# A change to a kernel

A Trainium2 kernel in raw Bass. Each change is traced through the code before it is run; then its result is given, and at the end why.

## The inputs

From the reference program:

~~~python
kernel_name = 'mk_macaron_d1_jaxref_r8_7475c8'
~~~

The reference program's inputs, by name, type and shape:

~~~text
L0_attn_x: float32 [2, 512, 256]
L0_attn_Wq: float32 [256, 128]
L0_attn_Wk: float32 [256, 128]
L0_attn_Wkg1: float32 [256, 16]
L0_attn_Wkg2: float32 [16, 128]
L0_attn_bkg2: float32 [128]
L0_attn_Wv: float32 [256, 256]
L0_attn_Wg: float32 [256, 256]
L0_attn_bg: float32 [256]
L0_attn_Wo: float32 [256, 256]
L0_attn_ln1_w: float32 [256]
L0_attn_ln2_w: float32 [256]
L0_attn_W1: float32 [256, 704]
L0_attn_W3: float32 [256, 704]
L0_attn_W2: float32 [704, 256]
L0_ffn_weight: float32 [256, 256]
L0_ffn_bias: float32 [256]
~~~

## The kernel

This version passes the check below. Parts that the changes do not touch are left out, as marked.

~~~python
from collections import Counter
from contextlib import ExitStack
import numpy as np
import concourse.bass as bass
from concourse import mybir
F32 = mybir.dt.float32
BF16 = mybir.dt.bfloat16
F16 = mybir.dt.float16
ALU = mybir.AluOpType
ACT = mybir.ActivationFunctionType
AX = mybir.AxisListType
P = 128
B, L, D = 2, 512, 256
KC = D // P
H = 16
KD = D // 2 // H
HD = D // H
RANK = 16
HID = 704
FULL = HID // P
LAST = HID - FULL * P
OCT = P // H
QMAX = 127.0
OFFSET = 1536.0
ROUND = 12582912.0 + 0x6600
EPS = 1e-5
NORMALIZER = 16.0
KSCALE = float(D // H) ** -0.5
TABLES = {"exp": "natural_log_exp_and_others", "silu": "silu_and_others"}
TILES = B * L // P
UNITS = [(0, 0, 1), (0, 1, 1), (0, 2, 2), (1, 0, 2), (1, 2, 1), (1, 3, 1)]
NU = len(UNITS)
WIDEST = P * max(count for _, _, count in UNITS)
def whole(block):
    return block.bitcast(F16).rearrange("p (n two) -> p n two", two=2)[:, :, 0]
def batch(u):
    return UNITS[u][0]
def count(u):
    return UNITS[u][2]
def width(u):
    return P * UNITS[u][2]
def first_tile(u):
    b, first, _ = UNITS[u]
    return b * (L // P) + first
def tiles_of(u):
    return first_tile(u), first_tile(u) + count(u)
def tiles(u):
    return slice(*tiles_of(u))
def tokens(u):
    return slice(P * first_tile(u), P * first_tile(u) + width(u))
def own(u):
    _, first, _ = UNITS[u]
    return slice(P * first, P * first + width(u))
ORDER = (0, 2, 4, 6, 1, 3, 5, 7)
GROUP = 4
NG = HD // GROUP
JOINED = [512 // width(u) for u in range(NU)]
SCANS = [HD // n for n in JOINED]
CONTINUED = [u for u in range(NU) if UNITS[u][1]]
SHARED = {5: 0}
BIG = 4000.0
PAIRS = 3
def stages(text):
    return [tuple(int(w) if w.isdigit() else w for w in stage.split()) for stage in text.split(",")]
STAGES = {
    "sync": stages(
        "x 0, x 1, x 2, wload kg, x 3, wload wv, x 4, wload wkq, x 5, wload wgo, wload w13, wload w2, load 0 0, "
        "load 0 2, load 0 4, load 0 6, load 0 1, load 0 3, load 0 5, load 0 7, load 1 0, load 1 2, load 1 4, load "
        "1 6, load 1 1, load 1 3, load 1 5, load 1 7, load 2 0, load 2 2, load 2 4, load 2 6, load 2 1, load 2 3, "
        "load 2 5, load 2 7, load 3 0, load 3 2, load 3 4, load 3 6, load 3 1, load 3 3, load 3 5, load 3 7, load "
        "4 0, load 4 2, load 4 4, load 4 6, load 4 1, load 4 3, load 4 5, load 4 7, load 5 0, load 5 2, load 5 4, "
        "load 5 6, load 5 1, load 5 3, load 5 5, load 5 7, store 0, store 1, store 2, store 3, store 4, store 5"),
    "gpsimd": stages(
        "bias, xb 0, xb 1, xb 2, xb 3, xs 1 0, nbz, wvc, xs 1 1, xs 1 2, nm 0, xb 4, xs 1 3, xs 1 4, nm 1, decay "
        "0, xb 5, kv 0 0, kv 0 2, kv 0 4, kv 0 6, xs 1 5, kv 0 1, nrs 3, kv 0 3, kv 0 5, nm 2, nm 3, decay 1, kv "
        "0 7, nrs 4, kv 1 0, kv 1 2, kv 1 4, kv 1 6, kv 1 1, kv 1 3, kv 1 5, kv 1 7, nm 4, decay 2, kv 2 0, kv 2 "
        "2, kv 2 4, kv 2 6, mrs 0, nrs 5, kv 2 1, kv 2 3, nm 5, skip 0, kv 2 5, kv 2 7, kv 3 0, kv 3 2, decay 3, "
        "kv 3 4, mrs 1, kv 3 6, kv 3 1, kv 3 3, kv 3 5, kv 3 7, kv 4 0, mrs 2, kv 4 2, kv 4 4, kv 4 6, kv 4 1, kv "
        "4 3, kv 4 5, kv 4 7, decay 4, kv 5 0, kv 5 2, kv 5 4, skip 1, skip 2, kv 5 6, kv 5 1, decay 5, kv 5 3, "
        "kv 5 5, kv 5 7, x2b 0, mrs 3, mrs 4, x2b 1, x2b 2, skip 3, mrs 5, skip 4, skip 5, xs 2 0, xs 2 1, xs 2 "
        "2, x2b 3, x2b 4, xs 2 3, x2b 5, xs 2 4, xs 2 5"),
    "vector": stages(
        "consts, stats 1 0, stats 1 1, wmax, wround, wqT, amax 1 0, amax 1 1, stats 1 2, stats 1 3, vsum, ffn 1 "
        "0, stats 1 4, moments 0, amax 1 2, norm1 0, amax 1 3, ffn 1 1, stats 1 5, moments 1, ffn 1 2, amax 1 4, "
        "norm1 1, moments 2, ffn 1 3, norm1 2, amax 1 5, ffn 1 4, moments 3, scan 0 0, moments 4, scan 0 1, qs 0 "
        "0, qs 0 1, scan 0 2, scan 0 3, qs 0 2, qs 0 3, ffn 1 5, carry 1 0, og 0, scan 1 0, scan 1 1, on 0, qs 1 "
        "0, qs 1 1, carry 1 1, res 0, scan 1 2, scan 1 3, qs 1 2, qs 1 3, moments 5, carry 2 0, og 1, scan 2 0, "
        "scan 2 1, on 1, scan 2 2, scan 2 3, res 1, qs 2 0, qs 2 1, carry 2 1, hid 0 0, scan 2 4, hid 0 1, scan 2 "
        "5, hid 0 2, scan 2 6, scan 2 7, qs 2 2, qs 2 3, x2 0, scan 3 0, scan 3 1, stats 2 0, og 2, on 2, qs 3 0, "
        "hid 1 0, scan 3 2, res 2, scan 3 3, hid 1 1, scan 3 4, scan 3 5, scan 3 6, qs 3 1, hid 1 2, scan 3 7, qs "
        "3 2, qs 3 3, carry 4 0, scan 4 0, x2 1, hid 2 0, carry 4 1, scan 4 1, og 3, qs 4 0, scan 4 2, hid 2 1, "
        "on 3, hid 2 2, scan 4 3, res 3, carry 5 0, carry 5 1, qs 4 1, qs 4 2, qs 4 3, stats 2 1, scan 5 0, scan "
        "5 1, og 4, x2 2, amax 2 0, on 4, stats 2 2, qs 5 0, qs 5 1, scan 5 2, res 4, hid 3 0, scan 5 3, hid 3 1, "
        "qs 5 2, qs 5 3, hid 3 2, amax 2 1, amax 2 2, og 5, on 5, x2 3, res 5, hid 4 0, hid 4 1, hid 4 2, stats 2 "
        "3, x2 4, hid 5 0, hid 5 1, stats 2 4, ffn 2 0, hid 5 2, amax 2 3, amax 2 4, ffn 2 1, x2 5, stats 2 5, "
        "ffn 2 2, amax 2 5, ffn 2 3, ffn 2 4, ffn 2 5"),
    "scalar": stages(
        "cen 1 0, cen 1 1, wround, wdiag, round 1 0, round 1 1, wqT, hws, xqT 1 0, xqT 1 1, cen 1 2, cen 1 3, cen "
        "1 4, gw, nrs 0, round 1 2, xnT 1 0, xqT 1 2, v 0, round 1 3, nrs 1, z 0, xqT 1 3, round 1 4, k 0, xnT 1 "
        "1, cen 1 5, xqT 1 4, nrs 2, k 1, z 1, v 1, a 0, xnT 1 2, table silu, g 0, g 1, g 2, round 1 5, xin 0, "
        "norm1 3, v 2, xqT 1 5, xnT 1 3, table exp, a 1, osq 0, z 2, xin 1, rstd 0, k 2, norm1 4, xin 2, xnT 1 4, "
        "k 3, z 3, sq 0, v 3, a 2, v 4, osq 1, k 4, norm2 0, z 4, rstd 1, table silu, g 3, norm1 5, xnT 2 0, g 4, "
        "silu 0 0, xnT 1 5, sq 1, xin 3, silu 0 1, silu 0 2, xin 4, table exp, a 3, v 5, k 5, norm2 1, z 5, osq "
        "2, xnT 2 1, rstd 2, table silu, silu 1 0, silu 1 1, sq 2, norm2 2, g 5, xnT 2 2, silu 1 2, silu 2 0, "
        "table exp, a 4, osq 3, table silu, silu 2 1, table exp, rstd 3, table silu, silu 2 2, table exp, a 5, "
        "cen 2 0, sq 3, norm2 3, osq 4, xin 5, xnT 2 3, cen 2 1, rstd 4, table silu, silu 3 0, sq 4, cen 2 2, "
        "norm2 4, silu 3 1, silu 3 2, osq 5, xnT 2 4, round 2 0, round 2 1, table exp, rstd 5, sq 5, table silu, "
        "silu 4 0, round 2 2, norm2 5, silu 4 1, silu 4 2, xnT 2 5, cen 2 3, xqT 2 0, xqT 2 1, silu 5 0, silu 5 "
        "1, silu 5 2, cen 2 4, round 2 3, xqT 2 2, round 2 4, cen 2 5, xqT 2 3, xqT 2 4, round 2 5, xqT 2 5"),
    "tensor": stages(
        "warm0 14, wquant, wscale, xqT 1 0, xqT 1 1, ffn 1 0, warm 5, gatew, warm 5, xnT 1 0, ffn 1 1, xqT 1 2, v "
        "0, ffn 1 2, kz 0, xqT 1 3, warm 8, xnT 1 1, ffn 1 3, q 0, xqT 1 4, kz 1, q 1, ffn 1 4, v 1, xnT 1 2, g "
        "0, g 1, g 2, v 2, xqT 1 5, xnT 1 3, kz 2, ffn 1 5, sum 0 0, sum 0 1, q 2, var 0, kz 3, wo 0, xnT 1 4, v "
        "3, sum 1 0, v 4, kz 4, sum 1 1, g 3, var 1, q 3, xnT 2 0, wo 1, g 4, xnT 1 5, up 0 0, up 0 1, up 0 2, v "
        "5, kz 5, down 0 0, down 0 1, down 0 2, sum 2 0, sum 2 1, q 4, xnT 2 1, var 2, up 1 0, wo 2, up 1 1, g 5, "
        "down 1 0, down 1 1, xnT 2 2, up 1 2, up 2 0, down 1 2, sum 3 0, sum 3 1, up 2 1, var 3, up 2 2, wo 3, q "
        "5, down 2 0, down 2 1, sum 4 0, sum 4 1, xnT 2 3, down 2 2, var 4, up 3 0, wo 4, up 3 1, up 3 2, sum 5 "
        "0, sum 5 1, xnT 2 4, down 3 0, var 5, down 3 1, down 3 2, wo 5, up 4 0, up 4 1, up 4 2, xnT 2 5, down 4 "
        "0, down 4 1, xqT 2 0, xqT 2 1, down 4 2, up 5 0, up 5 1, ffn 2 0, up 5 2, down 5 0, xqT 2 2, ffn 2 1, "
        "down 5 1, down 5 2, ffn 2 2, xqT 2 3, xqT 2 4, ffn 2 3, ffn 2 4, xqT 2 5, ffn 2 5"),
}
ROTATING = (4, 5, 6, 7)
DECAY_BANK, Q_BANK, O_BANK = 0, 1, 3
def keys_of(s):
    if s[0] in ("sum", "q", "warm", "warm0"):
        return []
    if s[0] == "wquant":
        return [("wqT", k) for k in range(KC)]
    if s[0] == "wscale":
        return [("ws",)]
    if s[0] == "up":
        return [("upa", *s[1:]), ("upb", *s[1:])]
    if s[0] == "down":
        return [("x2", s[1])]
    return [s]
def bank_plan():
# ... lines 137 to 140 left out
    for at, s in enumerate(STAGES["tensor"]):
        def idle():
            return min((number for number in ROTATING if number not in held), key=used.get)
        if s[0] == "warm":
            plan[("warm", at)] = (idle(), 0, last.get(idle()))
        for key in keys_of(s):
            n += 1
            if key not in plan:
# ... lines 149 to 151 left out
                last[number] = key
                held.add(number)
            left[key] -= 1
            used[plan[key][0]] = n
            if not left[key]:
                held.discard(plan[key][0])
    return plan
PLAN = bank_plan()
def macaron_block(nc, x, w_ffn, small, gate, w_v, w_kq, w_go, w_up, w_down, out):
    ctx = ExitStack()
    with ctx:
        def sb(name, shape, dt=F32):
            return ctx.enter_context(nc.sbuf_tensor(name, shape, dt))
        def sem(name):
            return ctx.enter_context(nc.semaphore(name))
        x_in = sb("x_in", [P, TILES, D])
        x1 = sb("x1", [P, TILES, D])
        xin = sb("xin", [P, TILES, D])
        cen = sb("cen", [P, TILES, D])
        xqT = sb("xqT", [P, KC, B * L], BF16)
        xT = sb("xT", [P, KC, B * L])
        k_sb = sb("k_sb", [P, B * L])
        v_sb = sb("v_sb", [P, 2 * B * L])
        lg = sb("lg", [P, 2, WIDEST])
        rl = sb("rl", [P, 2, WIDEST])
        gs = sb("gs", [P, 2 * B * L])
        gl = sb("gl", [P, 2, WIDEST])
        gl_first = sb("gl_first", [P, 2])
        first = sb("first", [P, 2])
        kv = sb("kv", [P, sum(HD * width(u) for u in range(NU) if u not in SHARED)])
        qs = sb("qs", [P, 2, OCT * WIDEST])
        osq = sb("osq", [P, 2, 2 * WIDEST])
        og = sb("og", [P, 2, 2 * WIDEST])
        sil = sb("sil", [P, 2, 2 * WIDEST])
        hid = sb("hid", [P, 2, FULL * WIDEST])
        hid_last = sb("hid_last", [P, 2, WIDEST])
        wv = sb("wv", [P, KC, D])
        wkq = sb("wkq", [P, 2, KC, P])
        wgo = sb("wgo", [P, 4, D])
        gw = sb("gw", [P, KC, P])
        wup = sb("wup", [P, KC, 2 * HID])
        w2 = sb("w2", [P, FULL + 1, D])
        vsum = sb("vsum", [P, KC * H])
        ident = sb("ident", [P, P])
        ident16 = sb("ident16", [P, P], F16)
        ones = sb("ones", [P, P])
        zeros = sb("zeros", [P, 512], BF16)
        headmean = sb("headmean", [P, P])
        pick = sb("pick", [P, 2, 32])
        w_in = sb("w_in", [P, 2, D])
        wqT = sb("wqT", [P, KC, D], BF16)
        wdiag = sb("wdiag", [P, 2, P])
        half_ws = sb("half_ws", [P, D])
        smalls = sb("smalls", [P, 7 + D])
# ... lines 206 to 210 left out
        half_exp = sb("half_exp", [P, 2, 2])
        stats = sb("stats", [P, TILES, 6])
        mv = sb("mv", [P, 3, TILES, 2])
        var = sb("var", [P, 2, TILES])
        amax = sb("amax", [P, 2, TILES])
        xs = sb("xs", [P, 2, TILES])
        inv = sb("inv", [P, 2, TILES])
        nvar = sb("nvar", [P, 2, TILES])
        nrs = sb("nrs", [P, 2, TILES])
        nm = sb("nm", [P, 2, TILES])
        ssum = sb("ssum", [P, TILES])
        mrs = sb("mrs", [P, TILES])
        bank = [ctx.enter_context(nc.psum_tensor(f"bank{i}", [P, 512], F32)) for i in range(8)]
        filled = {i: sem(f"filled{i}") for i in ROTATING}
# ... lines 225 to 233 left out
        scalar_step = sem("scalar_step")
        pool_step = sem("pool_step")
        matrices_ready = sem("matrices_ready")
        wscale_ready = sem("wscale_ready")
# ... lines 238 to 259 left out
        v_ready = sem("v_ready")
        v_spread = [[sem(f"v_spread{i}_{c}") for c in range(OCT)] for i in range(2)]
        k_ready = sem("k_ready")
        q_ready = sem("q_ready")
# ... lines 264 to 268 left out
        first_ready = sem("first_ready")
        xin_ready = sem("xin_ready")
        g_ready = sem("g_ready")
        kv_ready = sem("kv_ready")
        scanned = sem("scanned")
        carried = sem("carried")
# ... lines 275 to 318 left out
        def to_fill(key):
            number, _, former = PLAN[key]
            if former:
                nc.tensor.wait_ge(*emptied_by(former))
                if former[0] == "kz":
                    nc.tensor.wait_ge(rl_ready, former[1] + 1)
            return bank[number], filled[number]
        def complete(eng, key):
            number, fills, _ = PLAN[key]
            eng.wait_ge(filled[number], fills)
            return bank[number]
        def rows_of(a, u):
            b, first, count = UNITS[u]
            return a[b, first * P:(first + count) * P, :].rearrange("(i p) c -> p i c", p=P)
        def all_of(a, u):
            return a[:, tiles(u), :].rearrange("p i c -> p (i c)")
        def gated(u):
            return gs[:, 2 * tokens(u).start:2 * tokens(u).stop]
        def segments(u):
            base = sum(HD * width(v) for v in range(SHARED.get(u, u)))
            return kv[:, base:base + HD * width(u)].rearrange("p (s n) -> p s n", n=width(u))
        def values(u):
            return v_sb[:, 2 * tokens(u).start:2 * tokens(u).stop]
        def nth_pair(u, c):
            return OCT * u + ORDER.index(c) + 1
        def pair(c):
            at = 2 * ORDER.index(c)
            return slice(at, at + 2)
        def quads(g):
            return slice(GROUP * g, GROUP * g + GROUP)
        def products(u, par):
            return qs[:, par, 0:OCT * width(u)].rearrange("p (s n) -> p s n", n=width(u))
        def scans_before(u):
            return sum(SCANS[:u])
        def halves_before(u):
            return 2 * sum(v < u for v in CONTINUED)
# ... lines 355 to 361 left out
        def _(sync):
            for s in STAGES["sync"]:
# ... lines 364 to 380 left out
                elif s[0] == "load":
                    _, u, c = s
                    sync.wait_ge(v_ready, u + 1)
                    if u in SHARED and c == ORDER[0]:
                        former = SHARED[u]
                        sync.wait_ge(qs_ready, NG * (former + 1))
                        sync.wait_ge(carried, halves_before(former + 2))
                    if u >= 2:
                        sync.wait_ge(kv_ready, nth_pair(u - 2, c))
                    n = 2 * width(u)
                    src = values(u)[c::OCT, :]
# ... lines 392 to 399 left out
        def _(pool):
# ... lines 401 to 416 left out
            steps = 0
            def step():
                nonlocal steps
                steps += 1
                return steps
            for s in STAGES["gpsimd"]:
                if s[0] == "bias":
                    pool.wait_ge(small_loaded, 16)
                    pool.tensor_scalar(half_bias[:, :], half_bias[:, :], 0.5, 0.0, ALU.mult, ALU.add
                                       ).then_inc(const_step, 1)
                elif s[0] == "nbz":
                    pool.wait_ge(small_loaded, 16)
                    pool.tensor_scalar(nbz[:, :], bz[:, :], -1.0, 0.0, ALU.mult, ALU.add).then_inc(nbz_ready, 1)
                elif s[0] == "wvc":
                    pool.wait_ge(vsum_ready, 1)
                    for k in range(KC):
                        for t in range(2):
                            half = wv[:, k, t * P:t * P + P].rearrange("p (h c) -> p h c", h=H)
                            ins = pool.tensor_tensor(half, half, vsum[:, k * H:k * H + H].unsqueeze(2).broadcast_to([P, H, OCT]),
                                                     ALU.add)
                        ins.then_inc(wv_ready, 1)
                elif s[0] == "xb":
# ... lines 439 to 441 left out
                    pool.tensor_tensor(x1[:, tiles(u), :], x_in[:, tiles(u), :],
                                       half_bias[:, :].unsqueeze(1).broadcast_to([P, count(u), D]), ALU.add
                                       ).then_inc(xb_ready, 1)
                elif s[0] == "xs":
                    _, st, u = s
                    pool.wait_ge(moments_ready[st], u + 1)
                    pool.tensor_scalar(var[:, st - 1, tiles(u)], mv[:, 2 * st - 2, tiles(u), 1], 1.0, EPS, ALU.mult, ALU.add
                                       ).then_inc(pool_step, 1)
                    pool.wait_ge(pool_step, step())
                    pool.tensor_tensor(var[:, st - 1, tiles(u)], var[:, st - 1, tiles(u)], half_exp[:, 0, 0:count(u)], ALU.pow
                                       ).then_inc(pool_step, 1)
                    pool.wait_ge(pool_step, step())
                    pool.wait_ge(amax_ready[st], u + 1)
                    pool.tensor_tensor(xs[:, st - 1, tiles(u)], amax[:, st - 1, tiles(u)], var[:, st - 1, tiles(u)], ALU.mult
                                       ).then_inc(pool_step, 1)
                    pool.wait_ge(pool_step, step())
                    pool.tensor_scalar(xs[:, st - 1, tiles(u)], xs[:, st - 1, tiles(u)], 1.0 / QMAX, 1e-12, ALU.mult, ALU.max
                                       ).then_inc(xs_ready[st], 1)
                elif s[0] == "nrs":
                    u = s[1]
                    pool.wait_ge(nvar_ready, u + 1)
                    pool.tensor_tensor(nrs[:, :, tiles(u)], nvar[:, :, tiles(u)], half_exp[:, :, 0:count(u)], ALU.pow
                                       ).then_inc(nrs_ready[u], 1)
                elif s[0] == "nm":
                    u = s[1]
                    pool.wait_ge(nrs_ready[u], 1)
                    for r in range(2):
                        ins = pool.tensor_tensor(nm[:, r, tiles(u)], mv[:, 1, tiles(u), 0], nrs[:, r, tiles(u)], ALU.mult)
                    ins.then_inc(pool_step, 1)
                    pool.wait_ge(pool_step, step())
                    pool.tensor_scalar(nm[:, :, tiles(u)], nm[:, :, tiles(u)], -1.0, 0.0, ALU.mult, ALU.add
                                       ).then_inc(nm_ready, 1)
                elif s[0] == "kv":
                    _, u, c = s
                    T = width(u)
                    pool.wait_ge(k_ready, u + 1)
                    pool.wait_ge(v_spread[u % 2][c], 16 * (u // 2 + 1))
                    both = segments(u)[:, pair(c), :]
                    pool.tensor_tensor(both, both, k_sb[:, tokens(u)].unsqueeze(1).broadcast_to([P, 2, T]), ALU.mult
                                       ).then_inc(kv_ready, 1)
                elif s[0] == "decay":
                    u = s[1]
                    T = width(u)
                    pool.wait_ge(rl_ready, u + 1)
                    pool.wait_ge(ln_ready, u + 1)
                    if u >= 2:
                        pool.wait_ge(a_ready, u - 1)
                    pool.tensor_tensor(gl_first[:, u % 2:u % 2 + 1], lg[:, u % 2, 0:1], rl[:, u % 2, 0:1], ALU.add)
                    pool.tensor_tensor(gl[:, u % 2, 1:T], lg[:, u % 2, 1:T], rl[:, u % 2, 1:T], ALU.add
                                       ).then_inc(gl_ready, 1)
                elif s[0] == "mrs":
                    u = s[1]
                    pool.wait_ge(ssum_ready, u + 1)
                    pool.tensor_scalar(mrs[:, tiles(u)], ssum[:, tiles(u)], 1.0 / D, EPS, ALU.mult, ALU.add
                                       ).then_inc(pool_step, 1)
                    pool.wait_ge(pool_step, step())
                    pool.tensor_tensor(mrs[:, tiles(u)], mrs[:, tiles(u)], half_exp[:, 0, 0:count(u)], ALU.pow).then_inc(mrs_ready, 1)
                elif s[0] == "skip":
                    u = s[1]
                    pool.wait_ge(res_ready, u + 1)
                    pool.tensor_tensor(x1[:, tiles(u), :], x1[:, tiles(u), :], xin[:, tiles(u), :], ALU.add
                                       ).then_inc(skip_ready, 1)
                elif s[0] == "x2b":
                    u = s[1]
                    pool.wait_ge(x2_ready, u + 1)
                    pool.wait_ge(const_step, 8)
                    pool.tensor_tensor(xin[:, tiles(u), :], x1[:, tiles(u), :],
                                       half_bias[:, :].unsqueeze(1).broadcast_to([P, count(u), D]), ALU.add
                                       ).then_inc(x2b_ready, 1)
        @block.scalar
        def _(act):
# ... lines 513 to 516 left out
            steps = 0
            def step():
                nonlocal steps
                steps += 1
                return steps
            for s in STAGES["scalar"]:
# ... lines 523 to 558 left out
                elif s[0] == "xqT":
                    _, st, u = s
                    T = width(u)
                    pb = complete(act, s)
                    act.activation(xqT[:, :, tokens(u)], pb[:, 0:KC * T].rearrange("p (k n) -> p k n", k=KC),
                                   ACT.Identity, bias=rounder[:, 1:2]).then_inc(xqT_ready[st], 1)
                elif s[0] == "nrs":
                    u = s[1]
                    act.wait_ge(nvar_ready, u + 1)
                    act.activation(nrs[:, :, tiles(u)], nvar[:, :, tiles(u)], ACT.Ln).then_inc(scalar_step, 1)
                    act.wait_ge(scalar_step, step())
                    act.activation(nrs[:, :, tiles(u)], nrs[:, :, tiles(u)], ACT.Exp, scale=-0.5).then_inc(nrs_ready[u], 1)
                elif s[0] == "norm1":
                    u = s[1]
# ... lines 573 to 577 left out
                elif s[0] == "xnT":
                    _, st, u = s
                    T = width(u)
# ... lines 581 to 587 left out
                elif s[0] == "z":
                    u = s[1]
                    T = width(u)
# ... lines 591 to 602 left out
                elif s[0] == "a":
                    u = s[1]
                    T = width(u)
                    act.wait_ge(gl_ready, u + 1)
                    if u in CONTINUED:
                        if u - 2 in CONTINUED:
                            act.wait_ge(carried, halves_before(u - 1))
                        act.activation(first[:, u % 2:u % 2 + 1], gl_first[:, u % 2:u % 2 + 1], ACT.Exp,
                                       scale=-1.0 / NORMALIZER).then_inc(first_ready, 1)
                    if u:
                        act.wait_ge(scanned, scans_before(u))
                    decays = bank[DECAY_BANK][:, :].rearrange("p (s n) -> p s n", n=T)
                    act.activation(decays, gl[:, u % 2, 0:T].unsqueeze(1).broadcast_to([P, JOINED[u], T]), ACT.Exp,
                                   scale=-1.0 / NORMALIZER).then_inc(a_ready, 1)
                elif s[0] == "v":
                    u = s[1]
                    T = width(u)
                    pb = complete(act, s)
                    act.activation(values(u), pb[:, 0:2 * T], ACT.Copy).then_inc(v_ready, 1)
                elif s[0] == "k":
                    u = s[1]
                    T = width(u)
# ... lines 625 to 633 left out
                elif s[0] == "g":
                    u = s[1]
                    T = width(u)
# ... lines 637 to 641 left out
                elif s[0] == "osq":
                    u = s[1]
                    T = width(u)
# ... lines 645 to 648 left out
                elif s[0] == "rstd":
                    u = s[1]
                    T = width(u)
# ... lines 652 to 661 left out
                elif s[0] == "mrs":
                    u = s[1]
                    act.wait_ge(ssum_ready, u + 1)
                    act.activation(mrs[:, tiles(u)], ssum[:, tiles(u)], ACT.Ln, scale=1.0 / D, bias=epsc[:, :]
                                   ).then_inc(scalar_step, 1)
                    act.wait_ge(scalar_step, step())
                    act.activation(mrs[:, tiles(u)], mrs[:, tiles(u)], ACT.Exp, scale=-0.5).then_inc(mrs_ready, 1)
                elif s[0] == "norm2":
                    u = s[1]
# ... lines 671 to 674 left out
                elif s[0] == "silu":
                    _, u, n = s
                    T = width(u)
# ... lines 678 to 688 left out
        def _(pe):
            def project(dst, weights, u):
                for k in range(KC):
                    mm = pe.matmul(dst, weights[k], xT[:, k, tokens(u)], start=(k == 0), stop=(k == KC - 1))
                return mm
            for at, s in enumerate(STAGES["tensor"]):
# ... lines 695 to 726 left out
                elif s[0] in ("xqT", "xnT"):
                    kind, st, u = s
                    T = width(u)
# ... lines 730 to 756 left out
                elif s[0] == "kz":
                    u = s[1]
                    T = width(u)
# ... lines 760 to 765 left out
                elif s[0] == "v":
                    u = s[1]
                    T = width(u)
# ... lines 769 to 774 left out
                elif s[0] == "q":
                    u = s[1]
                    T = width(u)
# ... lines 778 to 782 left out
                elif s[0] == "g":
                    u = s[1]
                    T = width(u)
# ... lines 786 to 791 left out
                elif s[0] == "sum":
                    _, u, par = s
                    T = width(u)
# ... lines 795 to 804 left out
                elif s[0] == "var":
                    u = s[1]
                    T = width(u)
# ... lines 808 to 813 left out
                elif s[0] == "wo":
                    u = s[1]
                    T = width(u)
# ... lines 817 to 824 left out
                elif s[0] == "up":
                    _, u, n = s
                    T = width(u)
# ... lines 828 to 838 left out
                elif s[0] == "down":
                    _, u, n = s
                    T = width(u)
# ... lines 842 to 860 left out
        def _(dve):
            steps = 0
            def step():
                nonlocal steps
                steps += 1
                return steps
            def moments(src, which, u, done):
                for i in range(*tiles_of(u)):
                    ins = dve.bn_stats(stats[:, i, :], src[:, i, :])
                ins.then_inc(vector_step, 1)
                dve.wait_ge(vector_step, step())
                for i in range(*tiles_of(u)):
                    ins = dve.bn_aggr(mv[:, which, i, :], stats[:, i, :])
                ins.then_inc(done, 1)
            for s in STAGES["vector"]:
                if s[0] == "consts":
                    dve.memset(zeros[:, :], 0.0).then_inc(zeros_ready, 1)
                    dve.wait_ge(const_step, 6)
                    dve.tensor_reduce(headmean[:, 0:H], ident[:, :].rearrange("p (m h) -> p h m", h=H), AX.X, ALU.add
                                      ).then_inc(vector_step, 1)
                    dve.wait_ge(vector_step, step())
                    dve.tensor_scalar(headmean[:, H:P].rearrange("p (m h) -> p m h", h=H),
                                      headmean[:, 0:H].unsqueeze(1).broadcast_to([P, OCT - 1, H]), 1.0 / HD, None,
                                      ALU.mult).then_inc(vector_step, 1)
                    dve.wait_ge(vector_step, step())
                    dve.tensor_copy(headmean[:, 0:H], headmean[:, H:2 * H]).then_inc(matrices_ready, 1)
                    for par in range(2):
# ... lines 888 to 890 left out
                elif s[0] == "wmax":
                    dve.wait_ge(w_loaded, 16)
                    dve.tensor_reduce(wst[:, 0:2], w_in[:, :, :], AX.X, ALU.max, apply_absolute_value=True
                                      ).then_inc(vector_step, 1)
                    dve.wait_ge(vector_step, step())
                    dve.tensor_scalar(wst[:, 2:4], wst[:, 0:2], 1e-8, 1.0 / QMAX, ALU.max, ALU.mult
                                      ).then_inc(vector_step, 1)
                    dve.wait_ge(vector_step, step())
                    dve.reciprocal(wst[:, 4:6], wst[:, 2:4]).then_inc(wscale_ready, 1)
                elif s[0] == "wround":
# ... lines 901 to 903 left out
                elif s[0] == "wqT":
                    pb = complete(dve, ("wqT", 1))
                    dve.tensor_scalar(wqT[:, 1, :], pb[:, 0:D], -OFFSET, None, ALU.add).then_inc(wqT_ready[1], 1)
                elif s[0] == "vsum":
                    dve.wait_ge(loaded["wv"], 16)
# ... lines 909 to 911 left out
                    ins.then_inc(vector_step, 1)
                    dve.wait_ge(vector_step, step())
                    dve.tensor_scalar(vsum[:, :], vsum[:, :], -1.0 / HD, None, ALU.mult).then_inc(vsum_ready, 1)
                elif s[0] == "stats":
                    _, st, u = s
# ... lines 917 to 921 left out
                elif s[0] == "cen":
# ... lines 923 to 925 left out
                    for i in range(*tiles_of(u)):
                        ins = dve.tensor_scalar(cen[:, i, :], src[:, i, :], mv[:, 2 * st - 2, i, 0:1], -1.0,
                                                ALU.subtract, ALU.mult)
                    ins.then_inc(centered[st], 1)
                elif s[0] == "xqT":
                    _, st, u = s
                    T = width(u)
                    pb = complete(dve, s)
                    dve.tensor_scalar(xqT[:, :, tokens(u)], pb[:, 0:KC * T].rearrange("p (k n) -> p k n", k=KC),
                                      -OFFSET, None, ALU.add).then_inc(xqT_ready[st], 1)
                elif s[0] == "xnT":
                    _, st, u = s
                    T = width(u)
# ... lines 939 to 941 left out
                    for k in range(KC):
                        ins = dve.tensor_scalar(xT[:, k, tokens(u)], pb[:, k * T:k * T + T],
                                                lnw[:, st - 1, k:k + 1], None, ALU.mult)
                    ins.then_inc(xT_ready[st], 1)
                elif s[0] == "v":
                    u = s[1]
                    T = width(u)
                    pb = complete(dve, s)
                    dve.tensor_copy(values(u), pb[:, 0:2 * T]).then_inc(v_ready, 1)
                elif s[0] == "amax":
                    _, st, u = s
                    dve.wait_ge(centered[st], u + 1)
                    dve.tensor_reduce(amax[:, st - 1, tiles(u)], cen[:, tiles(u), :], AX.X, ALU.max,
                                      apply_absolute_value=True).then_inc(amax_ready[st], 1)
                    dve.wait_ge(amax_ready[st], u + 1)
                    dve.reciprocal(inv[:, st - 1, tiles(u)], amax[:, st - 1, tiles(u)]).then_inc(vector_step, 1)
                    dve.wait_ge(vector_step, step())
                    dve.tensor_scalar(inv[:, st - 1, tiles(u)], inv[:, st - 1, tiles(u)], -QMAX, -EPS ** -0.5 * 1e12,
                                      ALU.mult, ALU.max).then_inc(inv_ready[st], 1)
                elif s[0] == "round":
                    _, st, u = s
                    dve.wait_ge(inv_ready[st], u + 1)
                    for i in range(*tiles_of(u)):
                        ins = dve.tensor_scalar(cen[:, i, :], cen[:, i, :], inv[:, st - 1, i:i + 1], ROUND,
                                                ALU.mult, ALU.add)
                    ins.then_inc(xq_ready[st], 1)
                elif s[0] == "ffn":
                    _, st, u = s
                    pb = complete(dve, s)
# ... lines 971 to 973 left out
                    for i in range(count(u)):
                        tile = first_tile(u) + i
                        ins = dve.scalar_tensor_tensor(out=pb[:, i * D:i * D + D], in0=pb[:, i * D:i * D + D],
                                                       scalar=xs[:, st - 1, tile:tile + 1], in1=half_ws[:, :],
                                                       op0=ALU.mult, op1=ALU.mult)
                    ins.then_inc(vector_step, 1)
                    dve.wait_ge(vector_step, step())
                    if st == 1:
                        dve.wait_ge(xb_ready, u + 1)
                        base, dst = x1, x1
                    else:
                        dve.wait_ge(x2b_ready, u + 1)
                        base, dst = xin, x_in
                    dve.tensor_tensor(all_of(dst, u), all_of(base, u), pb[:, 0:count(u) * D], ALU.add
                                      ).then_inc(ffn_done[st], 1)
                elif s[0] == "moments":
                    u = s[1]
                    dve.wait_ge(ffn_done[1], u + 1)
                    moments(x1, 1, u, vector_step)
                    dve.wait_ge(vector_step, step())
                    dve.tensor_scalar(nvar[:, 0, tiles(u)], mv[:, 1, tiles(u), 1], EPS, None, ALU.add)
                    dve.tensor_scalar(nvar[:, 1, tiles(u)], mv[:, 1, tiles(u), 1], 1.0 + EPS, EPS * EPS,
                                      ALU.mult, ALU.add).then_inc(nvar_ready, 1)
                elif s[0] == "norm1":
                    u = s[1]
                    dve.wait_ge(nrs_ready[u], 1)
                    for i in range(*tiles_of(u)):
                        ins = dve.tensor_scalar(cen[:, i, :], x1[:, i, :], mv[:, 1, i, 0:1],
                                                nrs[:, 1, i:i + 1], ALU.subtract, ALU.mult)
                    ins.then_inc(xn_ready[1][u], 1)
                elif s[0] == "carry":
                    _, u, half = s
                    cols = slice(half * HD // 2, (half + 1) * HD // 2)
                    dve.wait_ge(first_ready, CONTINUED.index(u) + 1)
                    dve.wait_ge(kv_ready, OCT * u + OCT // 2 * (half + 1))
                    dve.wait_ge(scanned, scans_before(u - 1) + SCANS[u - 1] // 2 * (half + 1))
                    dve.scalar_tensor_tensor(out=segments(u)[:, cols, 0], in0=segments(u - 1)[:, cols, width(u - 1) - 1],
                                             scalar=first[:, u % 2:u % 2 + 1], in1=segments(u)[:, cols, 0],
                                             op0=ALU.mult, op1=ALU.add).then_inc(carried, 1)
                elif s[0] == "scan":
                    _, u, g = s
                    n = JOINED[u]
                    dve.wait_ge(a_ready, u + 1)
                    if u in CONTINUED:
                        dve.wait_ge(carried, halves_before(u) + 2 * g // SCANS[u] + 1)
                    else:
                        dve.wait_ge(kv_ready, OCT * u + n // 2 * (g + 1))
                    slot = segments(u)[:, n * g:n * g + n, :].rearrange("p s n -> p (s n)")
                    dve.tensor_tensor_scan(slot, bank[DECAY_BANK][:, :], slot, 0.0, ALU.mult, ALU.add
                                           ).then_inc(scanned, 1)
                elif s[0] == "qs":
                    _, u, g = s
                    T = width(u)
                    par, half = divmod(g, 2)
                    dve.wait_ge(q_ready, u + 1)
                    dve.wait_ge(scanned, scans_before(u) + SCANS[u] // NG * (g + 1))
                    if u:
                        dve.wait_ge(summed, 2 * u - 1 + par)
                    query = bank[Q_BANK + u % 2][:, 0:T].unsqueeze(1).broadcast_to([P, GROUP, T])
                    dve.tensor_tensor(products(u, par)[:, quads(half), :], segments(u)[:, quads(g), :], query,
                                      ALU.mult).then_inc(qs_ready, 1)
                elif s[0] == "og":
                    u = s[1]
                    T = width(u)
# ... lines 1038 to 1040 left out
                    dve.wait_ge(g_ready, u + 1)
                    dve.tensor_tensor(og[:, u % 2, 0:2 * T], gated(u), bank[O_BANK][:, 0:2 * T], ALU.mult
                                      ).then_inc(og_ready, 1)
                elif s[0] == "on":
                    u = s[1]
                    T = width(u)
# ... lines 1047 to 1049 left out
                    rstd = bank[number][:, 0:T].unsqueeze(1).broadcast_to([P, 2, T])
                    rows = og[:, u % 2, 0:2 * T].rearrange("p (t n) -> p t n", t=2)
                    dve.tensor_tensor(rows, rows, rstd, ALU.mult).then_inc(on_ready, 1)
                elif s[0] == "res":
                    u = s[1]
                    pb = complete(dve, ("wo", u))
                    dve.wait_ge(xin_ready, u + 1)
                    dve.tensor_tensor(all_of(xin, u), all_of(xin, u), pb[:, 0:count(u) * D], ALU.add
                                      ).then_inc(res_ready, 1)
                elif s[0] == "hid":
                    _, u, n = s
                    T = width(u)
                    i = PAIRS * u + n
                    if u >= 2:
                        complete(dve, ("x2", u - 2))
                    dve.wait_ge(silu_ready, i + 1)
                    pb = complete(dve, ("upb", u, n))
                    if n < PAIRS - 1:
                        dve.tensor_tensor(hid[:, u % 2, 2 * n * T:2 * n * T + 2 * T], sil[:, i % 2, 0:2 * T],
                                          pb[:, 0:2 * T], ALU.mult).then_inc(hid_ready, 1)
                    else:
                        pa = complete(dve, ("upa", u, n))
                        dve.tensor_tensor(hid[:, u % 2, 2 * n * T:2 * n * T + T], sil[:, i % 2, 0:T], pb[:, 0:T], ALU.mult)
                        dve.tensor_tensor(hid_last[LAST:P, u % 2, 0:T], sil[LAST:P, i % 2, T:2 * T],
                                          pa[LAST:P, T:2 * T], ALU.mult).then_inc(hid_ready, 1)
                elif s[0] == "x2":
                    u = s[1]
                    pb = complete(dve, ("x2", u))
                    dve.wait_ge(skip_ready, u + 1)
                    dve.tensor_tensor(all_of(x1, u), all_of(x1, u), pb[:, 0:count(u) * D], ALU.add
                                      ).then_inc(x2_ready, 1)
def rows(w):
    return w.reshape(-1, P, w.shape[1]).transpose(1, 0, 2)
def by_column(w):
    return w.reshape(-1, H, HD).transpose(0, 2, 1).reshape(-1, D)
def by_halves(w):
    return w.reshape(-1, H, 2, OCT).transpose(0, 2, 1, 3).reshape(-1, D)
def laid_out(L0_attn_x, L0_attn_Wq, L0_attn_Wk, L0_attn_Wkg1, L0_attn_Wkg2, L0_attn_bkg2, L0_attn_Wv, L0_attn_Wg,
             L0_attn_bg, L0_attn_Wo, L0_attn_ln1_w, L0_attn_ln2_w, L0_attn_W1, L0_attn_W3, L0_attn_W2,
# ... lines 1089 to 1108 left out
def kernel(**inputs):
    import concourse.bacc as bacc
    from concourse.bass_utils import run_bass_kernel_spmd
    nc = bacc.Bacc("TRN2", target_bir_lowering=False, num_devices=1)
    arrays = laid_out(**{name: np.asarray(a) for name, a in inputs.items()})
    args = [nc.dram_tensor(name, a.shape, mybir.dt.from_np(a.dtype), kind="ExternalInput").ap()
            for name, a in arrays.items()]
    out = nc.dram_tensor("out", (B, L, D), F32, kind="ExternalOutput").ap()
    macaron_block(nc, *args, out)
    r = run_bass_kernel_spmd(nc, [arrays], core_ids=[0])
    return r.results[0]["out"]
~~~

## The check

Each version is built for the chip and then run in the instruction-level simulator with its race detector on. The run must end, and the outputs must be finite and agree with the reference within bounds. A version can fail by a data race, a semaphore race, a deadlock, NaN or inf, wrong values, a read of memory that it has not written, or a refusal by the build. The simulator fills memory that was never written with NaN and refuses most reads of bytes that still belong to an earlier tile.

## Change 1, to the kernel above

~~~diff
--- before.py
+++ after.py
@@ -73,27 +73,27 @@
     "gpsimd": stages(
         "bias, xb 0, xb 1, xb 2, xb 3, xs 1 0, nbz, wvc, xs 1 1, xs 1 2, nm 0, xb 4, xs 1 3, xs 1 4, nm 1, decay "
         "0, xb 5, kv 0 0, kv 0 2, kv 0 4, kv 0 6, xs 1 5, kv 0 1, nrs 3, kv 0 3, kv 0 5, nm 2, nm 3, decay 1, kv "
-        "0 7, nrs 4, kv 1 0, kv 1 2, kv 1 4, kv 1 6, kv 1 1, kv 1 3, kv 1 5, kv 1 7, nm 4, decay 2, kv 2 0, kv 2 "
-        "2, kv 2 4, kv 2 6, mrs 0, nrs 5, kv 2 1, kv 2 3, nm 5, skip 0, kv 2 5, kv 2 7, kv 3 0, kv 3 2, decay 3, "
-        "kv 3 4, mrs 1, kv 3 6, kv 3 1, kv 3 3, kv 3 5, kv 3 7, kv 4 0, mrs 2, kv 4 2, kv 4 4, kv 4 6, kv 4 1, kv "
-        "4 3, kv 4 5, kv 4 7, decay 4, kv 5 0, kv 5 2, kv 5 4, skip 1, skip 2, kv 5 6, kv 5 1, decay 5, kv 5 3, "
-        "kv 5 5, kv 5 7, x2b 0, mrs 3, mrs 4, x2b 1, x2b 2, skip 3, mrs 5, skip 4, skip 5, xs 2 0, xs 2 1, xs 2 "
-        "2, x2b 3, x2b 4, xs 2 3, x2b 5, xs 2 4, xs 2 5"),
+        "0 7, nrs 4, kv 1 0, kv 1 2, kv 1 4, kv 1 6, kv 1 1, kv 1 3, kv 1 5, kv 1 7, carry 1 0, carry 1 1, nm 4, "
+        "decay 2, kv 2 0, kv 2 2, kv 2 4, kv 2 6, mrs 0, nrs 5, kv 2 1, kv 2 3, nm 5, skip 0, kv 2 5, kv 2 7, "
+        "carry 2 0, carry 2 1, kv 3 0, kv 3 2, decay 3, kv 3 4, mrs 1, kv 3 6, kv 3 1, kv 3 3, kv 3 5, kv 3 7, kv "
+        "4 0, mrs 2, kv 4 2, kv 4 4, kv 4 6, kv 4 1, kv 4 3, kv 4 5, kv 4 7, decay 4, carry 4 0, carry 4 1, kv 5 "
+        "0, kv 5 2, kv 5 4, skip 1, skip 2, kv 5 6, kv 5 1, decay 5, kv 5 3, kv 5 5, kv 5 7, carry 5 0, carry 5 "
+        "1, x2b 0, mrs 3, mrs 4, x2b 1, x2b 2, skip 3, mrs 5, skip 4, skip 5, xs 2 0, xs 2 1, xs 2 2, x2b 3, x2b "
+        "4, xs 2 3, x2b 5, xs 2 4, xs 2 5"),
     "vector": stages(
         "consts, stats 1 0, stats 1 1, wmax, wround, wqT, amax 1 0, amax 1 1, stats 1 2, stats 1 3, vsum, ffn 1 "
         "0, stats 1 4, moments 0, amax 1 2, norm1 0, amax 1 3, ffn 1 1, stats 1 5, moments 1, ffn 1 2, amax 1 4, "
         "norm1 1, moments 2, ffn 1 3, norm1 2, amax 1 5, ffn 1 4, moments 3, scan 0 0, moments 4, scan 0 1, qs 0 "
-        "0, qs 0 1, scan 0 2, scan 0 3, qs 0 2, qs 0 3, ffn 1 5, carry 1 0, og 0, scan 1 0, scan 1 1, on 0, qs 1 "
-        "0, qs 1 1, carry 1 1, res 0, scan 1 2, scan 1 3, qs 1 2, qs 1 3, moments 5, carry 2 0, og 1, scan 2 0, "
-        "scan 2 1, on 1, scan 2 2, scan 2 3, res 1, qs 2 0, qs 2 1, carry 2 1, hid 0 0, scan 2 4, hid 0 1, scan 2 "
-        "5, hid 0 2, scan 2 6, scan 2 7, qs 2 2, qs 2 3, x2 0, scan 3 0, scan 3 1, stats 2 0, og 2, on 2, qs 3 0, "
-        "hid 1 0, scan 3 2, res 2, scan 3 3, hid 1 1, scan 3 4, scan 3 5, scan 3 6, qs 3 1, hid 1 2, scan 3 7, qs "
-        "3 2, qs 3 3, carry 4 0, scan 4 0, x2 1, hid 2 0, carry 4 1, scan 4 1, og 3, qs 4 0, scan 4 2, hid 2 1, "
-        "on 3, hid 2 2, scan 4 3, res 3, carry 5 0, carry 5 1, qs 4 1, qs 4 2, qs 4 3, stats 2 1, scan 5 0, scan "
-        "5 1, og 4, x2 2, amax 2 0, on 4, stats 2 2, qs 5 0, qs 5 1, scan 5 2, res 4, hid 3 0, scan 5 3, hid 3 1, "
-        "qs 5 2, qs 5 3, hid 3 2, amax 2 1, amax 2 2, og 5, on 5, x2 3, res 5, hid 4 0, hid 4 1, hid 4 2, stats 2 "
-        "3, x2 4, hid 5 0, hid 5 1, stats 2 4, ffn 2 0, hid 5 2, amax 2 3, amax 2 4, ffn 2 1, x2 5, stats 2 5, "
-        "ffn 2 2, amax 2 5, ffn 2 3, ffn 2 4, ffn 2 5"),
+        "0, qs 0 1, scan 0 2, scan 0 3, qs 0 2, qs 0 3, ffn 1 5, og 0, scan 1 0, scan 1 1, on 0, qs 1 0, qs 1 1, "
+        "res 0, scan 1 2, scan 1 3, qs 1 2, qs 1 3, moments 5, og 1, scan 2 0, scan 2 1, on 1, scan 2 2, scan 2 "
+        "3, res 1, qs 2 0, qs 2 1, hid 0 0, scan 2 4, hid 0 1, scan 2 5, hid 0 2, scan 2 6, scan 2 7, qs 2 2, qs "
+        "2 3, x2 0, scan 3 0, scan 3 1, stats 2 0, og 2, on 2, qs 3 0, hid 1 0, scan 3 2, res 2, scan 3 3, hid 1 "
+        "1, scan 3 4, scan 3 5, scan 3 6, qs 3 1, hid 1 2, scan 3 7, qs 3 2, qs 3 3, scan 4 0, x2 1, hid 2 0, "
+        "scan 4 1, og 3, qs 4 0, scan 4 2, hid 2 1, on 3, hid 2 2, scan 4 3, res 3, qs 4 1, qs 4 2, qs 4 3, stats "
+        "2 1, scan 5 0, scan 5 1, og 4, x2 2, amax 2 0, on 4, stats 2 2, qs 5 0, qs 5 1, scan 5 2, res 4, hid 3 "
+        "0, scan 5 3, hid 3 1, qs 5 2, qs 5 3, hid 3 2, amax 2 1, amax 2 2, og 5, on 5, x2 3, res 5, hid 4 0, hid "
+        "4 1, hid 4 2, stats 2 3, x2 4, hid 5 0, hid 5 1, stats 2 4, ffn 2 0, hid 5 2, amax 2 3, amax 2 4, ffn 2 "
+        "1, x2 5, stats 2 5, ffn 2 2, amax 2 5, ffn 2 3, ffn 2 4, ffn 2 5"),
     "scalar": stages(
         "cen 1 0, cen 1 1, wround, wdiag, round 1 0, round 1 1, wqT, hws, xqT 1 0, xqT 1 1, cen 1 2, cen 1 3, cen "
         "1 4, gw, nrs 0, round 1 2, xnT 1 0, xqT 1 2, v 0, round 1 3, nrs 1, z 0, xqT 1 3, round 1 4, k 0, xnT 1 "
@@ -178,6 +178,7 @@
         gl = sb("gl", [P, 2, WIDEST])
         gl_first = sb("gl_first", [P, 2])
         first = sb("first", [P, 2])
+        brought = sb("brought", [P, 2, HD])
         kv = sb("kv", [P, sum(HD * width(u) for u in range(NU) if u not in SHARED)])
         qs = sb("qs", [P, 2, OCT * WIDEST])
         osq = sb("osq", [P, 2, 2 * WIDEST])
@@ -479,6 +480,17 @@
                     both = segments(u)[:, pair(c), :]
                     pool.tensor_tensor(both, both, k_sb[:, tokens(u)].unsqueeze(1).broadcast_to([P, 2, T]), ALU.mult
                                        ).then_inc(kv_ready, 1)
+                elif s[0] == "carry":
+                    _, u, half = s
+                    cols = slice(half * HD // 2, (half + 1) * HD // 2)
+                    pool.wait_ge(first_ready, CONTINUED.index(u) + 1)
+                    pool.wait_ge(kv_ready, OCT * u + OCT // 2 * (half + 1))
+                    pool.wait_ge(scanned, scans_before(u - 1) + SCANS[u - 1] // 2 * (half + 1))
+                    pool.tensor_scalar(brought[:, u % 2, cols], segments(u - 1)[:, cols, width(u - 1) - 1],
+                                       first[:, u % 2:u % 2 + 1], 0.0, ALU.mult, ALU.add).then_inc(pool_step, 1)
+                    pool.wait_ge(pool_step, step())
+                    pool.tensor_tensor(segments(u)[:, cols, 0], segments(u)[:, cols, 0], brought[:, u % 2, cols], ALU.add
+                                       ).then_inc(carried, 1)
                 elif s[0] == "decay":
                     u = s[1]
                     T = width(u)
@@ -1001,15 +1013,6 @@
                         ins = dve.tensor_scalar(cen[:, i, :], x1[:, i, :], mv[:, 1, i, 0:1],
                                                 nrs[:, 1, i:i + 1], ALU.subtract, ALU.mult)
                     ins.then_inc(xn_ready[1][u], 1)
-                elif s[0] == "carry":
-                    _, u, half = s
-                    cols = slice(half * HD // 2, (half + 1) * HD // 2)
-                    dve.wait_ge(first_ready, CONTINUED.index(u) + 1)
-                    dve.wait_ge(kv_ready, OCT * u + OCT // 2 * (half + 1))
-                    dve.wait_ge(scanned, scans_before(u - 1) + SCANS[u - 1] // 2 * (half + 1))
-                    dve.scalar_tensor_tensor(out=segments(u)[:, cols, 0], in0=segments(u - 1)[:, cols, width(u - 1) - 1],
-                                             scalar=first[:, u % 2:u % 2 + 1], in1=segments(u)[:, cols, 0],
-                                             op0=ALU.mult, op1=ALU.add).then_inc(carried, 1)
                 elif s[0] == "scan":
                     _, u, g = s
                     n = JOINED[u]
~~~

### Trace

1. The hunks, in order.
 - The `gpsimd` list gains `carry u 0, carry u 1` for u = 1, 2, 4, 5: after `kv 1 7`, after `kv 2 7`, after `decay 4` and after `kv 5 7`.
 - The `vector` list loses the same eight stages, and its other stages keep their order.
 - A new SBUF tensor `brought` is [P, 2, 16] F32.
 - The Pool program gains a `carry` branch that reads `first` and `segments(u-1)`, writes `brought` and `segments(u)`, and increments `pool_step` and `carried`.
 - The DVE `carry` branch is removed.

2. Constants. Widths are 128, 128, 256, 256, 128, 128. `JOINED` is 4, 4, 2, 2, 4, 4 and `SCANS` is 4, 4, 8, 8, 4, 4. `scans_before` is 0, 4, 8, 16, 24, 28. `CONTINUED` is [1, 2, 4, 5], and `halves_before` for u = 1, 2, 4, 5 is 0, 2, 4, 6. Pool issues the carries in the order 1, 2, 4, 5, halves 0 then 1, so `carried` reaches 1 to 8 with the old meanings.

3. Operands. `segments(u-1)[:, cols, width(u-1)-1]` is [P, 8] with a stride of one segment, and `brought[:, u%2, cols]` is [P, 8]. The scalar `first[:, u%2:u%2+1]` is [P, 1] F32, and the second scalar is the immediate 0.0. All of it is in SBUF, so the rule in the Trainium skill's PSUM page that GpSimd cannot touch PSUM is kept. The result is first × last column + own first column, the same formula as the removed fused instruction; adding 0.0 changes nothing material.

4. Space. `brought` adds 128 bytes per partition. The printed large tensors sum to roughly 207,000 bytes against about 208 KiB usable (224 KiB less 16 KiB). Five declaration lines are left out, so no exact total can be formed; growth is small.

5. Is the product visible to the add? The `tensor_scalar` increments `pool_step`, then `pool.wait_ge(pool_step, step())` precedes the `tensor_tensor`. Every other printed `pool_step` increment is also followed by one `step()` wait, so the count stays exact and no two increments can meet one wait.

6. Can Pool read stale `segments(u)`? Carry 1 0 waits `kv_ready` ≥ 8+4 = 12, and carry 1 1 waits 16. `ORDER` places the first four pairs in columns 0–7. Carry 5 0 waits 44 and carry 5 1 waits 48. The explicit wait covers the products on the same engine.

7. Does the source column hold final scan values? Carry 1 0 waits `scanned` ≥ 2 and scans 0 0 and 0 1 cover columns 0–7. Carry 2 waits 6 and 8. Carry 4 0 waits 16+4 = 20, scans 3 0–3 3 at two columns each, again columns 0–7; carry 4 1 waits 24. Carry 5 waits 26 and 28. All match.

8. Removed DVE waits. A continued `scan` waits only on `a_ready` and `carried`; its `kv_ready` wait formerly came from the DVE carry. Scan 1 0 now waits `carried` ≥ 1, and that increment follows Pool's `kv_ready` ≥ 12. Scan 1 2 waits 0+4//4+1 = 2. Scan 2 3 waits 2+6//8+1 = 3 and scan 2 4 waits 4. Scan 5 2 waits 8. Each half is covered transitively. While Pool writes column 0 of segments 8–15, the first-half scans touch only segments 0–7.

9. Can `first` or `brought` be overwritten early? Slot 0 is used by u = 2 and 4. `a 4` waits `carried` ≥ `halves_before(3)` = 4 before writing `first`, and Pool carry 4 waits `first_ready` ≥ 3, which that activation raises; so both carry-2 readers are complete before `brought` slot 0 is rewritten. Slot 1 is used by u = 1 and 5. `a 5` has no such wait itself, yet it follows `a 4` on the scalar queue after `carried` ≥ 4 was seen, which includes carry 1. Carry 5 waits `first_ready` ≥ 4. Both slots are ordered.

10. Region shared by units 0 and 5: sync waits `carried` ≥ `halves_before(2)` = 2 before `load 5 0`. That increment follows the completed Pool read of unit 0's columns through the `pool_step` wait. The `qs_ready` ≥ 4 wait is unchanged.

11. Deadlock at carry 1. Pool stops before `nm 4` and `decay 2` until `a 1` writes `first` and scan 0 3 ends. `decay 1`, `nm 3` and `nrs 4` are already issued. Scan 0 3 needs `a 0` and kv 0. Scalar stages ahead of `a 1` use unit 3's `nm` at most (`norm1 3`); `norm1 4` comes after. `first` is written ahead of `a 1`'s `scanned` wait. The stop ends.

12. Deadlock at carry 2. Pool needs `a 2` and scan 1 3. `norm1 4` and `sq 0` precede `a 2`, needing `nm 4` and res 0; `nm 4` is earlier on Pool. Scan 1 3 needs `carried` 2 and res 0. `nrs 5` on Pool needs `moments 5`, which sits on DVE before scan 2 0, the first stage to need `carried` 3. No circle.

13. Deadlock at carry 4. Pool holds back kv 5, `skip 1` and `skip 2` until `a 4`, which follows `silu 2 0`. `norm2 2` needs `mrs 2`, already on Pool ahead. `sil` slot 0 at i = 6 was last used by hid 1 1, ahead of scan 4 0. `skip 1` is needed by `x2 1`, which on DVE lies after scan 4 0. Previously DVE itself stopped for `first_ready` 3 before `x2 1`, so `a 4` cannot need `x2 1`. The bank assignments through `emptied_by` are left out, but that earlier position bounds them too. Carry 4 1 needs scan 3 7, ahead of scan 4 0 on DVE.

14. Deadlock at carry 5. Pool holds `x2b 0`, `mrs 3` and `mrs 4` until `a 5` and scan 4 3. On scalar, `norm2 3` follows `a 5`. `silu 2 2` may need hid 2 0, hence `x2 1`, hence `skip 1`, which Pool issues before carry 5. Scan 4 3 needs `carried` 6, raised already. `x2 2` needs `skip 2`, also ahead. `ffn 2 0`, the first to need `x2b 0`, comes long after scan 5 3. The queues keep moving.

15. Weighing. Values, counts and slot reuse hold, and no queue cycle appears in the printed lines. The riskiest new access is Pool's add into column 0 of `segments(u)` beside the DVE scans; it is closed by the Pool `kv_ready` wait together with `dve.wait_ge(carried, halves_before(u) + 2 * g // SCANS[u] + 1)`. Residual doubt lies in the left-out lines. The forecast is a pass.

Verdict before the run: it passes the check (chance of passing: 89 in 100).

### Result

The version passed the check.

## Why change 1 passed

A near version deadlocked:

~~~text
DeadlockException: Deadlock detected!
simulate(): machine quiescent with 21 timeline(s) still parked — deadlock:
  Core 0: ACT waits for PL, PL waits for ACT.
  Core 0: ACT is stuck at I-952 (EventSemaphore, just before kernel.py:622): gl_ready (Sem198) is 4 and must be >= 5. PL I-536 (TensorTensor, kernel.py:502) would add 1, but comes 8 instructions after I-522, where PL is stuck; 1 more instruction would add to it.
  Core 0: PL is stuck at I-522 (EventSemaphore, just before kernel.py:489): first_ready (Sem200) is 2 and must be >= 3. ACT I-953 (Activation, kernel.py:622) would add 1, but comes 1 instruction after I-952, where ACT is stuck; 1 more instruction would add to it.
[cut]
~~~

From that version to this one:

~~~diff
--- before.py
+++ after.py
@@ -77,5 +77,5 @@
         "decay 2, kv 2 0, kv 2 2, kv 2 4, kv 2 6, mrs 0, nrs 5, kv 2 1, kv 2 3, nm 5, skip 0, kv 2 5, kv 2 7, "
         "carry 2 0, carry 2 1, kv 3 0, kv 3 2, decay 3, kv 3 4, mrs 1, kv 3 6, kv 3 1, kv 3 3, kv 3 5, kv 3 7, kv "
-        "4 0, mrs 2, kv 4 2, kv 4 4, kv 4 6, kv 4 1, kv 4 3, kv 4 5, kv 4 7, carry 4 0, carry 4 1, decay 4, kv 5 "
+        "4 0, mrs 2, kv 4 2, kv 4 4, kv 4 6, kv 4 1, kv 4 3, kv 4 5, kv 4 7, decay 4, carry 4 0, carry 4 1, kv 5 "
         "0, kv 5 2, kv 5 4, skip 1, skip 2, kv 5 6, kv 5 1, decay 5, kv 5 3, kv 5 5, kv 5 7, carry 5 0, carry 5 "
         "1, x2b 0, mrs 3, mrs 4, x2b 1, x2b 2, skip 3, mrs 5, skip 4, skip 5, xs 2 0, xs 2 1, xs 2 2, x2b 3, x2b "
~~~

The easiest place to break is the Pool order around `a 4`. The new Pool `carry` begins with `pool.wait_ge(first_ready, CONTINUED.index(u) + 1)`, which is 3 for u = 4. The activation that writes `first` raises it, and ahead of that activation stands `act.wait_ge(gl_ready, u + 1)`, which is 5. Only Pool's `decay 4` brings `gl_ready` to 5, so `decay 4` must be issued before `carry 4 0` on the same queue.

The passing list has `decay 4, carry 4 0, carry 4 1`. The near version had `carry 4 0, carry 4 1, decay 4`. Its message shows the circle: ACT stuck with `gl_ready` at 4 and needing 5, and PL stuck with `first_ready` at 2 and needing 3. The missing `gl_ready` increment, PL I-536, comes 8 instructions after the blocked I-522. Those two moved stages are the only difference between the versions.

The other units keep the same order: `decay 1`, `decay 2` and `decay 5` each precede their own carries. While `carry` stood on DVE, its wait stood on the DVE queue and did not itself block `decay 4` on Pool's queue. The deciding rule comes from the code, and the message confirms it: the wait blocks later work on its queue. The race detector's pass agrees with the `carried`, `kv_ready` and `pool_step` waits.

On a chip. No chip run of this version is shown, and a pass in the simulator leaves that open.

The trace in hindsight. Steps 11 to 14 looked for the right kind of failure, a queue cycle, and the pass agrees. They left out the edge that decides it: step 13 has Pool waiting "until `a 4`" but never quotes `gl_ready` or says that `decay 4` stands ahead of `carry 4 0`. Step 11 mentions `decay 1` as already issued without tying it to `a 1`, and the closing step names the column 0 add as the riskiest access instead. Steps 6 to 10 do close the data hazards. Steps 13 and 14 rested partly on left-out bank and `silu` lines, and step 4 on a partial sum; the build and the run settle both doubts for this version.

To carry over. When a stage with a wait moves to another engine's in-order queue, follow that wait to its producer and through the producer's own waits, and check that any increment owed by the new queue is issued ahead of the moved stage, for each unit.
